# A change to a kernel

A Trainium2 kernel in Tile. Each change is traced through the code before it is run; then its result is given, and at the end why.

## The reference

~~~python
import numpy as np
import jax
import jax.numpy as jnp
def _softmax(x, axis=-1):
    return jax.nn.softmax(x, axis=axis)
def _gelu(x):
    return jax.nn.gelu(x, approximate=True)
def _silu(x):
    return jax.nn.silu(x)
def _sigmoid(x):
    return jax.nn.sigmoid(x)
def _layernorm(x, axis=-1, eps=1e-05):
    m = jnp.mean(x, axis=axis, keepdims=True)
    v = jnp.var(x, axis=axis, keepdims=True)
    return (x - m) / jnp.sqrt(v + eps)
def _scatter_add(tgt, idx, src, axis=0):
    return tgt.at[idx].add(src)
def _segment_sum(src, seg, n):
    return jax.ops.segment_sum(src, seg, n)
kernel_name = 'mk_gnn_preln_d2_gnn_r8_844b83'
def setup_inputs(seed: int=0):
    np.random.seed(seed)
    _w = jnp.asarray
    def _rec_inputs():
        import jax
        import jax.numpy as jnp
        _gk = jax.random.key(seed)
        x = -0.0002117 + 1 * jax.random.normal(jax.random.fold_in(_gk, 1), (6250, 512), jnp.float32)
        src = jax.random.randint(jax.random.fold_in(_gk, 2), (100000,), 0, 6250, jnp.int32)
        dst = jnp.minimum((6250 * jax.random.uniform(jax.random.fold_in(_gk, 3), (100000,)) ** 2.0).astype(jnp.int32), 49999)
        _o = jnp.argsort(dst, stable=True)
        src = src[_o]
        dst = dst[_o]
        edge_attr_8 = jax.random.uniform(jax.random.fold_in(_gk, 13), (100000, 8), jnp.float32, 0.0, 1)
        return (x, src, dst, edge_attr_8)
    x, src, dst, edge_attr_8 = _rec_inputs()
    def _L0_gnn_setup():
        import jax, jax.numpy as jnp
        import numpy as np
        N = 6250
        E = 100000
        IN_DIM = 512
        OUT_DIM = 64
        NUM_HEADS = 8
        NEG_SLOPE = 0.2
        key = jax.random.key(seed)
        ks = jax.random.split(key, 8)
        feat = jax.random.normal(ks[0], (N, IN_DIM), dtype=jnp.float32)
        dist = jax.random.uniform(ks[1], (E, NUM_HEADS), dtype=jnp.float32)
        src = jax.random.randint(ks[2], (E,), 0, N, dtype=jnp.int32)
        dst = jax.random.randint(ks[3], (E,), 0, N, dtype=jnp.int32)
        W = jax.random.normal(ks[4], (NUM_HEADS * OUT_DIM, IN_DIM), dtype=jnp.float32) / np.sqrt(IN_DIM)
        b = jax.random.normal(ks[5], (NUM_HEADS * OUT_DIM,), dtype=jnp.float32) * 0.01
        w_att_src = jax.random.normal(ks[6], (NUM_HEADS, OUT_DIM), dtype=jnp.float32)
        w_att_dst = jax.random.normal(ks[7], (NUM_HEADS, OUT_DIM), dtype=jnp.float32)
        return {'feat': feat, 'dist': dist, 'src': src, 'dst': dst, 'W': W, 'b': b, 'w_att_src': w_att_src, 'w_att_dst': w_att_dst}
    _L0_gnn_all = _L0_gnn_setup()
    _L0_gnn_in = {k: v for k, v in _L0_gnn_all.items() if k in ('W', 'b', 'w_att_src', 'w_att_dst')}
    del _L0_gnn_all
    def _L1_gnn_setup():
        import jax, jax.numpy as jnp
        import numpy as np
        N_NODES = 1250
        N_EDGES = 20000
        IN_DIM = 512
        OUT_DIM = 512
        LN_EPS = 1e-05
        key = jax.random.key(seed)
        k_x, k_src, k_ws, k_wn = jax.random.split(key, 4)
        x = jax.random.normal(k_x, (N_NODES, IN_DIM), dtype=jnp.float32)
        edge_src = jax.random.randint(k_src, (N_EDGES,), 0, N_NODES, dtype=jnp.int32)
        edge_dst = jnp.repeat(jnp.arange(N_NODES, dtype=jnp.int32), N_EDGES // N_NODES)
        deg = jnp.full((N_NODES,), float(N_EDGES // N_NODES), dtype=jnp.float32)
        scale = 1.0 / np.sqrt(IN_DIM)
        W_self = jax.random.normal(k_ws, (OUT_DIM, IN_DIM), dtype=jnp.float32) * scale
        W_neigh = jax.random.normal(k_wn, (OUT_DIM, IN_DIM), dtype=jnp.float32) * scale
        bias = jnp.zeros((OUT_DIM,), dtype=jnp.float32)
        gamma = jnp.ones((OUT_DIM,), dtype=jnp.float32)
        beta = jnp.zeros((OUT_DIM,), dtype=jnp.float32)
        return {'x': x, 'edge_src': edge_src, 'edge_dst': edge_dst, 'deg': deg, 'W_self': W_self, 'W_neigh': W_neigh, 'bias': bias, 'gamma': gamma, 'beta': beta}
    _L1_gnn_all = _L1_gnn_setup()
    _L1_gnn_in = {k: v for k, v in _L1_gnn_all.items() if k in ('W_self', 'W_neigh', 'bias', 'gamma', 'beta')}
    del _L1_gnn_all
    return {'x': x, 'src': src, 'dst': dst, 'edge_attr_8': edge_attr_8, 'L0_gnn_W': _L0_gnn_in['W'], 'L0_gnn_b': _L0_gnn_in['b'], 'L0_gnn_w_att_src': _L0_gnn_in['w_att_src'], 'L0_gnn_w_att_dst': _L0_gnn_in['w_att_dst'], 'L1_gnn_W_self': _L1_gnn_in['W_self'], 'L1_gnn_W_neigh': _L1_gnn_in['W_neigh'], 'L1_gnn_bias': _L1_gnn_in['bias'], 'L1_gnn_gamma': _L1_gnn_in['gamma'], 'L1_gnn_beta': _L1_gnn_in['beta']}
def reference(x, src, dst, edge_attr_8, L0_gnn_W, L0_gnn_b, L0_gnn_w_att_src, L0_gnn_w_att_dst, L1_gnn_W_self, L1_gnn_W_neigh, L1_gnn_bias, L1_gnn_gamma, L1_gnn_beta):
    import jax
    import jax.numpy as jnp
    def _L0_gnn_ref(feat, dist, src, dst, W, b, w_att_src, w_att_dst):
        import jax, jax.numpy as jnp
        import numpy as np
        N = 6250
        E = 100000
        IN_DIM = 512
        OUT_DIM = 64
        NUM_HEADS = 8
        NEG_SLOPE = 0.2
        h = jax.nn.leaky_relu(feat @ W.T + b, negative_slope=NEG_SLOPE)
        h = h.reshape(N, NUM_HEADS, OUT_DIM)
        e_src = jnp.sum(h * w_att_src, axis=-1)
        e_dst = jnp.sum(h * w_att_dst, axis=-1)
        e = jax.nn.leaky_relu(e_src[src] + e_dst[dst], negative_slope=NEG_SLOPE)
        m = jax.ops.segment_max(e, dst, num_segments=N)
        ex = jnp.exp(e - m[dst])
        s = jax.ops.segment_sum(ex, dst, num_segments=N)
        a = ex / s[dst] * dist
        msg = h[src] * a[:, :, None]
        out = jax.ops.segment_sum(msg, dst, num_segments=N)
        return out.reshape(N, NUM_HEADS * OUT_DIM)
    def _L1_gnn_ref(x, edge_src, edge_dst, deg, W_self, W_neigh, bias, gamma, beta):
        import jax, jax.numpy as jnp
        import numpy as np
        N_NODES = 1250
        N_EDGES = 20000
        IN_DIM = 512
        OUT_DIM = 512
        LN_EPS = 1e-05
        n = x.shape[0]
        h_self = jnp.einsum('nd,od->no', x, W_self)
        neigh_sum = jax.ops.segment_sum(x[edge_src], edge_dst, num_segments=n)
        neigh_mean = neigh_sum / jnp.maximum(deg, 1.0)[:, None]
        h_neigh = jnp.einsum('nd,od->no', neigh_mean, W_neigh)
        h = h_self + h_neigh + bias
        mu = jnp.mean(h, axis=-1, keepdims=True)
        var = jnp.mean(jnp.square(h - mu), axis=-1, keepdims=True)
        h = (h - mu) * jax.lax.rsqrt(var + LN_EPS)
        return h * gamma + beta
    deg = jnp.maximum(jax.ops.segment_sum(jnp.ones(dst.shape, jnp.float32), dst, num_segments=6250), 1.0)
    h = jnp.maximum(_layernorm(x, axis=-1), 0.0)
    x = x + _L0_gnn_ref(h, edge_attr_8, src, dst, L0_gnn_W, L0_gnn_b, L0_gnn_w_att_src, L0_gnn_w_att_dst)
    h = jnp.maximum(_layernorm(x, axis=-1), 0.0)
    x = x + _L1_gnn_ref(h, src, dst, deg, L1_gnn_W_self, L1_gnn_W_neigh, L1_gnn_bias, L1_gnn_gamma, L1_gnn_beta)
    return x
_drawn_inputs = setup_inputs
def setup_inputs(seed=0):
    import zlib
    import numpy as np
    out = dict(_drawn_inputs(seed))
    spreads = {'L1_gnn_bias': (0.0, 0.1), 'L1_gnn_gamma': (1.0, 0.2), 'L1_gnn_beta': (0.0, 0.1)}
    factors = {'L0_gnn_b': 8.0}
    for name, (base, spread) in spreads.items():
        noise = np.random.default_rng([zlib.crc32(name.encode()), seed]).standard_normal(out[name].shape)
        drawn = base * np.exp(spread * noise) if base else spread * noise
        out[name] = jnp.asarray(drawn.astype(out[name].dtype))
    for name, factor in factors.items():
        out[name] = (out[name] * factor).astype(out[name].dtype)
    return out
~~~

## The kernel

This version passes the check below. Parts that the changes do not touch are left out, as marked.

~~~python
from contextlib import ExitStack
import concourse.bass as bass
import concourse.tile as tile
from concourse import mybir
from concourse.bass import ds
from concourse._compat import with_exitstack
FT = mybir.dt.float32
FR = mybir.dt.float32r
I32 = mybir.dt.int32
AF = mybir.ActivationFunctionType
OP = mybir.AluOpType
AX = mybir.AxisListType
N, D, E, H = 6250, 512, 100000, 8
NT = 49
NP = 57 * 128
SPARE = 49
NQ = 4
NL = 196
ES = NL * 128
T = 3
NW = 66
# ... lines 22 to 30 left out
LATES = 7
# ... lines 32 to 39 left out
def gnn_kernel(ctx, tc, x, srcp, dstp, attrp, wt0, b0, wsrc, wdst, wts, wtn, bias1, gamma1, beta1, out):
    nc = tc.nc
    V, A, G, S, P = nc.vector, nc.scalar, nc.gpsimd, nc.sync, nc.tensor
    order = ExitStack()
    order.enter_context(tc.manual_schedule())
    def dram(name, shape, dt=FT):
        return nc.dram_tensor(name, shape, dt, kind="Internal").ap()
    h0_d = dram("h0_d", [NT * 128, RW])
    ed_d = dram("ed_d", [NT * 128, H])
# ... lines 49 to 51 left out
    h1_d = dram("h1_d", [NP, D])
    con = ctx.enter_context(tc.tile_pool(name="con", bufs=1))
    m_ = [0]
    ps = ctx.enter_context(tc.tile_pool(name="ps", bufs=1, space=bass.MemoryType.PSUM))
    def bank(tag, bufs=1):
        if tag == "m":
            m_[0] ^= 1
            tag, bufs = ("b", "f")[m_[0]], 1
        return ps.tile([128, 512], FT, name="ps_" + tag, tag=tag, bufs=bufs)
# ... lines 61 to 64 left out
    def step(gen):
        return next(gen, None)
    pro = ExitStack()
    wp = pro.enter_context(tc.tile_pool(name="wp", bufs=1))
    A.preload_act_table_set("natural_log_exp_and_others")
    jp = wp.tile([128, 128], I32, name="jp")
    G.iota(jp, pattern=[[1, 128]], base=0, channel_multiplier=-1)
# ... lines 72 to 74 left out
    G.iota(iota, pattern=[[1, 256]], base=0, channel_multiplier=0, allow_small_or_imprecise_dtypes=True)
# ... lines 76 to 82 left out
    V.tensor_reduce(diag[:, 0:H], ident[:, 0:NQ * H].rearrange("p (q c) -> p c q", q=NQ), axis=AX.X, op=OP.add)
    V.tensor_copy(diag[:, H:H + 1], diag[:, 0:1])
    qm = con.tile([128, NQ], FT, name="qm")
    V.tensor_reduce(qm, ident[:, 0:NQ * H].rearrange("p (q c) -> p q c", q=NQ), axis=AX.X, op=OP.add)
    rhsf = []
    for i in range(2):
        t_ = con.tile([128, H + 1], FT, name=f"rhsf{i}")
        V.tensor_copy(t_, diag)
        rhsf.append(t_)
    exs = []
    for i in range(2):
        t_ = con.tile([128, T, NQ, H + 1], FT, name=f"ex{i}")
        V.memset(t_, 1.0)
        exs.append(t_)
    edb = []
    for i in range(6):
        t_ = con.tile([128, NQ * H], FT, name=f"edb{i}")
        G.memset(t_, 0.0)
        edb.append(t_)
# ... lines 102 to 104 left out
    def pad_rows():
        zrow = wp.tile([128, D + 16], FT, name="zrow")
        G.memset(zrow, 0.0)
        a, n = divmod(NP - N, 128)
# ... lines 109 to 114 left out
    ones2 = con.tile([2, 128], FR, name="ones2")
    V.tensor_copy(ones2, ones[0:2, :])
    def load_rows(tmp, src, eng=A):
        b2 = tmp.tile([128, D], FT, name="tmp_b")[0:2]
        eng.dma_start(b2, bass.AP(tensor=src.tensor, offset=src.offset, ap=[[0, 2], [1, D]]))
        return b2
    def split_rows(keep, tmp, b2, name, eng=V):
        hi = tmp.tile([128, D], FR, name="tmp_hi")[0:2]
# ... lines 123 to 126 left out
        rows = keep.tile([2, D], FR, name=name + "_rows")
# ... lines 128 to 130 left out
    def load_weight(tmp, w, name, eng=A):
        raw = tmp.tile([128, 4, D], FT, name=name + "_raw", bufs=1)
# ... lines 133 to 135 left out
    def split_weight(keep, raw, name, engs=(V, V, V, V)):
        hi = keep.tile([128, 4, D], FR, name=name + "_whi")
        lo = keep.tile([128, 4, D], FR, name=name + "_wlo")
        for k in range(4):
            A.activation(hi[:, k], raw[:, k], AF.Copy)
            engs[k].tensor_tensor(out=lo[:, k], in0=raw[:, k], in1=hi[:, k].bitcast(FT), op=OP.subtract)
        return hi, lo
    def rstd_of(pool, var, width, name, dest=None, n=None):
        n = n or width
        v, y, t_ = (pool.tile([128, width], FT, name=name + "_" + c)[:, 0:n] for c in "vyt")
        V.tensor_scalar(v, var, EPS, None, op0=OP.add)
        yield
        A.activation(y, v, AF.Ln)
        A.activation(y, y, AF.Exp, scale=-0.5)
        yield
        V.tensor_tensor(out=t_, in0=y, in1=y, op=OP.mult)
        yield
        V.tensor_tensor(out=t_, in0=t_, in1=v, op=OP.mult)
        yield
        V.tensor_scalar(t_, t_, -0.5, 1.5, op0=OP.mult, op1=OP.add)
        yield
        dest = y if dest is None else dest
        V.tensor_tensor(out=dest, in0=y, in1=t_, op=OP.mult)
        yield
        return dest
    idx = con.tile([128, NQ, NL], I32, name="idx")
# ... lines 162 to 172 left out
    dpool = pro.enter_context(tc.tile_pool(name="dpool", bufs=2))
    tmp = pro.enter_context(tc.tile_pool(name="tmp", bufs=1))
# ... lines 175 to 179 left out
    def load_x(g):
        n, t0 = sizes[g], first[g]
        xg[g] = dpool.tile([128, 5, D], FT, name="xg", bufs=4)
# ... lines 183 to 189 left out
    for i, w in enumerate((wsrc, wdst)):
        S.dma_start(watt[:, i], bass.AP(tensor=w.tensor, offset=w.offset, ap=[[0, 128], [1, D]]))
    load_x(3)
    ip = pro.enter_context(tc.tile_pool(name="ip", bufs=1))
    bqi = ip.tile([128, 3], I32, name="bqi")
    S.dma_start(bqi, bass.AP(tensor=dstp.tensor, offset=dstp.offset + 1 + E // 4, ap=[[0, 128], [E // 4, 3]]),
# ... lines 196 to 208 left out
    def i_convert():
        A.activation(dnf, dn, AF.Copy)
        yield
        A.activation(dpf, dp, AF.Copy)
# ... lines 213 to 240 left out
    def i_load():
        for q in range(NQ):
            sreg[q] = 0 if q == 0 else S.value_load(sint[0:1, q:q + 1], min_val=0, max_val=E)
            for t_, src, o in ((sn, srcp, 0), (dnn, dstp, 1), (dpp, dstp, 0)):
                S.dma_start(t_[:, q], src[ds(sreg[q] + o, ES)].rearrange("(f p e) -> p f e", p=98, e=128))
# ... lines 246 to 262 left out
    def i_float():
        for a_, b_ in ((dnnf, dnn), (snf, sn), (dppf, dpp)):
            for q in range(0, NQ, 2):
                A.activation(a_[:, q:q + 2], b_[:, q:q + 2], AF.Copy)
                yield
    dstt = ip.tile([128, NQ, NL], FT, name="dstt")
    def i_turn(srcs, dest, f):
# ... lines 270 to 273 left out
        A.activation(dest[:, :, f * 98:f * 98 + 98], pv, AF.Copy)
        yield
    def i_pen():
        pen = ip.tile([98, NQ, 2, 128], FT, name="pen_n")
        G.tensor_tensor(out=pen, in0=dnnf, in1=dppf, op=OP.subtract)
        yield
        yield
        G.tensor_scalar(pen, pen, 0.0, -BIG, op0=OP.is_gt, op1=OP.mult)
# ... lines 282 to 313 left out
    def i_rel():
        w = NW - 1
        for q in range(NQ):
            p_, q2 = divmod(q, 2)
            G.tensor_tensor(out=dsr[:, 0:w, p_, :, q2], in0=dstt[:, q, 0:w * T].rearrange("p (w j) -> p w j", j=T),
                            in1=bbs[:, q, 0:w].unsqueeze(2).to_broadcast([128, w, T]), op=OP.subtract)
            G.tensor_tensor(out=dsr[:, w, p_, 0:1, q2], in0=dstt[:, q, w * T:w * T + 1], in1=bbs[:, q, w:w + 1],
                            op=OP.subtract)
            yield
    def i_shift():
        for q in range(NQ):
            p_, q2 = divmod(q, 2)
            r = slice(64 * q2, 64 * q2 + 64)
# ... lines 327 to 341 left out
    sl = {}
    def i_slot1():
        G.iota(sl_at, pattern=[[SB, 10], [1, SA_]], base=S0, channel_multiplier=0, allow_small_or_imprecise_dtypes=True)
        G.iota(spare, pattern=[[0, 16], [1, 8]], base=SPARE, channel_multiplier=0, allow_small_or_imprecise_dtypes=True)
# ... lines 346 to 369 left out
        V.tensor_reduce(km[:, 0:1], kc, axis=AX.X, op=OP.max)
# ... lines 371 to 373 left out
        V.tensor_scalar(late, pcol[0:R], float(NT), 1000.0, op0=OP.is_ge, op1=OP.mult)
# ... lines 375 to 377 left out
        sl.update(rk=rk, key=key, jk=jk)
        yield
        yield
    def i_slot2():
        p = bank("s")
        P.transpose(p[0:R, 0:R], sl["key"].to_broadcast([R, R]), ident[0:R, 0:R])
        yield
        pos = ip.tile([R, 1], FT, name="pos")
        V.tensor_scalar(sl["jk"][:, 0:R], p[0:R, 0:R], sl["key"], 0.0, op0=OP.is_lt, op1=OP.add, accum_out=pos)
# ... lines 387 to 391 left out
        P.matmul(p2[0:R, 0:2], pm, sl["rk"], start=True, stop=True)
# ... lines 393 to 397 left out
        sl.update(rs=rs, u=u)
        yield
        yield
    def i_slot3():
        p = bank("s")
        P.transpose(p[0:R, 0:R], sl["u"].to_broadcast([R, R]), ident[0:R, 0:R])
# ... lines 404 to 416 left out
        V.tensor_tensor(out=r50[:, 0:1], in0=sl["rs"][:, 0:1], in1=r50[:, 1:2], op=OP.subtract)
# ... lines 418 to 424 left out
        sl.update(tm=tm)
        yield
    def i_flag():
# ... lines 428 to 438 left out
        V.tensor_reduce(f[:, 1:2], wn.rearrange("p q w -> p (q w)"), axis=AX.X, op=OP.max)
# ... lines 440 to 442 left out
        V.tensor_reduce(f[:, 2:3], d4, axis=AX.X, op=OP.min)
# ... lines 444 to 450 left out
        V.tensor_reduce(f[:, 3:4], d4, axis=AX.X, op=OP.max)
        V.tensor_scalar(f[:, 3:4], f[:, 3:4], float(ES), None, op0=OP.is_gt)
        V.tensor_scalar(f[:, 4:5], sl["tm"][0:1, NT - 1:NT], float(NS), None, op0=OP.is_ge)
# ... lines 454 to 458 left out
        V.tensor_reduce(f[:, 5:6], br[:, :, 0:n], axis=AX.XY, op=OP.max)
        V.tensor_reduce(f[:, 6:7], f[:, 0:6], axis=AX.X, op=OP.max)
# ... lines 461 to 465 left out
    def tables():
# ... lines 467 to 472 left out
        for f in range(2):
            yield from i_turn(snf, idx, f)
# ... lines 475 to 478 left out
    def stats(t):
# ... lines 480 to 484 left out
        if by_act(t):
            junk = dpool.tile([128, D], FT, name="junk_a", bufs=1)
            A.activation(junk, xg[g][:, i], AF.Copy, scale=-1.0 / D, accum_out=av[:, i, 0:1])
            A.activation(junk, xg[g][:, i], AF.Square, bias=av[:, i, 0:1], accum_out=av[:, i, 1:2])
# ... lines 489 to 503 left out
    def product(pt, hi, lo, whi_, wlo_, last, stop=False):
        for k in range(4):
            for a_, w_ in ((hi, whi_), (hi, wlo_), (lo, whi_)):
                P.matmul(pt, a_[:, k], w_[:, k], start=not last[0], stop=stop and k == 3 and w_ is whi_ and a_ is lo)
                last[0] = True
    def norm(t):
        g, i = where[t]
        st["hn", t] = hn = dpool.tile([128, D], FT, name="hn")
        A.activation(hn, xg[g][:, i], AF.Identity, scale=rsg[g][:, i:i + 1], bias=nbg[g][:, i:i + 1])
    def turn(t):
# ... lines 514 to 517 left out
        hi = dpool.tile([128, 4, 128], FR, name="hi", bufs=4)
        A.activation(hi.rearrange("p k n -> p (k n)"), pt, AF.Relu)
        lo = dpool.tile([128, 4, 128], FR, name="lo", bufs=4)
# ... lines 521 to 523 left out
    def multiply(t):
        hi, lo = st.pop(("hl", t))
        pm = bank_w()
        last = [False]
        product(pm, hi, lo, whi, wlo, last)
        P.matmul(pm, ones2, brow0, start=False, stop=True)
        st["pm", t] = pm
    def mult(t):
        pm = st.pop(("pm", t))
        raw = dpool.tile([128, D], FT, name="raw")
        A.activation(raw, pm, AF.Copy)
        hr = dpool.tile([128, RW + H], FT, name="hr", bufs=5)
        V.scalar_tensor_tensor(hr[:, 0:D], raw, 0.2, raw, op0=OP.mult, op1=OP.max)
        pr = dpool.tile([128, 2, D], FT, name="pr", bufs=3)
        (G if t < NT - 2 else V).tensor_tensor(out=pr, in0=hr[:, None, 0:D].to_broadcast([128, 2, D]), in1=watt, op=OP.mult)
        st["pr", t] = (pr, hr)
    def heads(t):
        pr, hr = st.pop(("pr", t))
        V.tensor_reduce(hr[:, D:RW + H], pr.rearrange("p a (h d) -> p (a h) d", d=64), axis=AX.X, op=OP.add)
        S.dma_start(h0_d[t * 128:(t + 1) * 128, :], hr[:, 0:RW])
        S.dma_start(ed_d[t * 128:(t + 1) * 128, :], hr[:, RW:RW + H])
    def run(gen):
        for _ in gen:
            pass
# ... lines 548 to 556 left out
    brow0 = split_rows(wp, tmp, b0_2, "b0", G)
# ... lines 558 to 576 left out
    for t in range(NT):
        if t + 3 < NT:
# ... lines 579 to 582 left out
        if t + 2 < NT:
            turn(t + 2)
        fill(3)
        if 2 <= t < NT:
            heads(t - 2)
        fill(3)
        if 0 < t < NT:
            multiply(t)
            mult(t)
            if t >= NT - 2:
                heads(t)
        for _ in range(3 if t == 0 else 2):
            if seen < min(NT, t + LEAD) and where[seen][0] in xg:
# ... lines 596 to 598 left out
        if t > 5:
            step(pads)
        if 1 <= t < NT - 3:
            step(tb)
        if t % 2 and 30 <= t < NT - 3:
            step(tb)
# ... lines 605 to 614 left out
    kp = ctx.enter_context(tc.tile_pool(name="kp", bufs=1))
    keep = kp.tile([128, LATES + 1, D], FT, name="keep")
    lay0 = ExitStack()
    gp = lay0.enter_context(tc.tile_pool(name="gp", bufs=1))
    penb = [gp.tile([NQ * H, T * 128 + 1], FT, name=f"penb{i}") for i in range(4)]
    gbuf = gp.tile([128, NB, NQ, T, RW], FT, name="gbuf")
    lp = lay0.enter_context(tc.tile_pool(name="lp", bufs=2))
    GT, ES_, OHs, OHTs, PEN, AT, ZP, E_, PB, ET, MF, MR, NX, EX, AA, WS, WC, CS, FP, FD, RS, F9, SA, AP_ = ({} for _ in range(24))
    breg = {}
    def njof(k):
        return T if k < NW - 1 else 1
# ... lines 626 to 630 left out
    def gather(k):
        GT[k] = g_ = gbuf[:, k % NB]
        tiles = [(q, j) for q, j in TILES if j < njof(k)]
        if k >= NW - 3:
            tiles.sort(key=lambda t: t[1])
        for q, j in tiles:
            c = k * T + j
            G.indirect_dma_start(out=g_[:, q, j, :], out_offset=None, in_=h0_d,
                                 in_offset=bass.IndirectOffsetOnAxis(ap=idx[:, q, c:c + 1], axis=0))
    def attr_turn(k, h):
        c, kk = divmod(k, CH)
# ... lines 642 to 645 left out
                AT[c] = lp.tile([128, H, NQ * CH * T], FT, name="at")
# ... lines 647 to 653 left out
    def attr_copy(k, h):
        if h in AP_:
            pv = AP_.pop(h)
            A.activation(AT[k // CH + 1][:, h:h + 4, 0:pv.shape[2]], pv, AF.Copy)
    def ed_tile(k, p):
        return edb[k // GRP[1] % 3 if p == 0 else 3 + k % 3]
    def load_edges(k):
        n = njof(k) * 128
        for p in (1, 0):
# ... lines 663 to 665 left out
            for q2 in range(2):
                S.dma_start(eb[64 * q2:64 * q2 + 64, (2 * p + q2) * H:(2 * p + q2 + 1) * H], ed_d[ds(base(k, 2 * p + q2), M), :])
        PEN[k] = pn = penb[k % 4]
        S.dma_start(pn[:, 0:n + 1], pen_d[:, k * T * 128:k * T * 128 + n + 1])
    def onehot(k, bufs=5):
        nj = njof(k)
        OHs[k] = oh = lp.tile([128, 2, T, 2, M], FT, name="oh", bufs=bufs)
# ... lines 673 to 681 left out
    def carry_sel(k, dt=FT):
# ... lines 683 to 685 left out
    def front_turn(k, p):
# ... lines 687 to 689 left out
        for j in range(njof(k)):
            P.transpose(pt[:, j * 128:j * 128 + 128], OHs[k][:, p, j].rearrange("e b n -> e (b n)"), ident)
    def front_copy(k, p):
        n = njof(k) * 128
        A.activation(OHTs[k][:, p, 0:n], FP.pop((k, p))[:, 0:n], AF.Copy)
    def front_dst(k):
        n = njof(k) * 128
# ... lines 697 to 700 left out
    def parts(k, i):
        return range(0, min(LA, njof(k))) if i == 0 else range(LA, njof(k))
# ... lines 703 to 707 left out
    def soft_pick(k, i):
        js = parts(k, i)
        if js:
            ES_[k, i] = es = lp.tile([128, (LA, T - LA)[i], NQ * H], FT, name=f"es{i}")
            A.activation(es[:, 0:len(js)].rearrange("p j (q h) -> p j q h", q=NQ),
                         GT[k][:, :, js[0]:js[-1] + 1, D:RW].rearrange("p q j h -> p j q h"), AF.Copy)
    def soft_copy(k):
        n = njof(k) * 128
        E_[k] = e = lp.tile([NQ * H, T * 128], FT, name="e")
        A.activation(e[:, 0:n], ZP[k][0:NQ * H, 0:n], AF.Copy)
    def max_before(k):
        n = njof(k) * 128
# ... lines 720 to 722 left out
    def max_ahead(k):
        n = min(LA, njof(k)) * 128
        NX[k] = nx = lp.tile([NQ * H, LA * 128], FT, name="nx", bufs=1)
        V.tensor_tensor_scan(nx[:, n - 1::-1], PEN[k][:, n:0:-1], ZP[k][0:NQ * H, n - 1::-1], ms[0:NQ * H], op0=OP.add,
                             op1=OP.max)
    def max_all(k):
        n = njof(k) * 128
# ... lines 730 to 734 left out
    def soft_turn(k, i):
# ... lines 736 to 739 left out
        for j in range(njof(k)):
            P.transpose(pb[:, i, j], src[:, j * 128:j * 128 + 128], ident[0:NQ * H, 0:NQ * H])
    def soft_back(k):
        ET[k] = t_ = lp.tile([128, 2, T * NQ * H], FT, name="et")
        w = njof(k) * NQ * H
        A.activation(t_[:, :, 0:w], PB[k][:, 0:2 * T * NQ * H].rearrange("p (i w) -> p i w", i=2)[:, :, 0:w], AF.Copy)
        E_.pop(k)
    def leaky(k):
        w = njof(k) * NQ * H
        t_ = ET[k][:, :, 0:w]
        pb = PB.pop(k)[:, 0:2 * T * NQ * H].rearrange("p (i w) -> p i w", i=2)[:, :, 0:w]
        V.scalar_tensor_tensor(t_, pb, 0.2, t_, op0=OP.mult, op1=OP.max)
    def soft_sub(k):
        e, m = (ET[k][:, i, 0:njof(k) * NQ * H] for i in range(2))
        V.tensor_tensor(out=e, in0=e, in1=m, op=OP.subtract)
    def soft_exp(k):
        nj = njof(k)
        EX[k] = ex = exs[k % 2]
        e = ET.pop(k)[:, 0].rearrange("p (j q h) -> p j q h", j=T, q=NQ)
        A.activation(ex[:, 0:nj, :, 0:H], e[:, 0:nj], AF.Exp)
    def weigh(k):
        nj = njof(k)
        AA[k] = aa = c_aa[:, k % 2 * 96:k % 2 * 96 + 96].rearrange("p (j q h) -> p j q h", j=T, q=NQ)
        c, kk = divmod(k, CH)
        nt = min(CH * T, NL - c * CH * T)
        at = AT[c][:, :, 0:NQ * nt].rearrange("p h (q t) -> p t q h", q=NQ)
# ... lines 766 to 777 left out
    def fac_exp(k):
        A.activation(FD[k][:, 3:4], FD[k][:, 2:3], AF.Exp)
    def fac_rows(k):
        RS[k] = rs = lp.tile([NQ * H, 256], FT, name="rsel", bufs=1)
# ... lines 782 to 797 left out
    def rescale(k):
        f9 = F9.pop(k)
        WC[k] = wc = lp.tile([128, 2, AW], FT, name="wc", bufs=1)
# ... lines 801 to 807 left out
    def message(k, p, i):
        if i < njof(k) - (njof(k) == T and not (p and k in IDLE)):
            eng = G if p and i and k in IDLE else V
            q = slice(2 * p, 2 * p + 2)
            x4 = GT[k][:, q, i, 0:D].rearrange("p b (h d) -> p b h d", h=H)
            eng.tensor_tensor(out=x4, in0=x4, in1=(AA if eng is V else A2)[k][:, i, q].unsqueeze(3).to_broadcast([128, 2, H, D // H]),
                              op=OP.mult)
    def message_part(k):
        if njof(k) == T:
            x3 = GT[k][:, 0, T - 1, 0:D // 2].rearrange("p (h d) -> p h d", d=D // H)
            V.tensor_tensor(out=x3, in0=x3, in1=AA[k][:, T - 1, 0, 0:H // 2].unsqueeze(2).to_broadcast([128, H // 2, D // H]),
                            op=OP.mult)
    def message_act(k, p, i):
        if njof(k) == T and p and k in IDLE:
            if i == 0:
                message(k, p, T - 1)
        elif njof(k) == T:
            q2, h0 = divmod(4 * i, H)
            for h in range(h0, h0 + 4):
                x_ = GT[k][:, 2 * p + q2, T - 1, h * 64:h * 64 + 64]
                A.activation(x_, x_, AF.Copy, scale=A2[k][:, T - 1, 2 * p + q2, h:h + 1])
    def add_up(k, p, j):
        if j >= njof(k):
            return
        oh, ex, g_ = OHs[k], EX[k], GT[k]
# ... lines 833 to 837 left out
        for q2 in range(2):
            r = slice(64 * q2, 64 * q2 + 64)
            P.matmul(w[r, :], oh[:, p, j, q2], g_[:, 2 * p + q2, j, 0:D], start=(j == 0), stop=False, skip_group_check=True)
        for q2 in range(2):
            r = slice(64 * q2, 64 * q2 + 64)
            P.matmul(sv[r, p], oh[:, p, j, q2], ex[:, j, 2 * p + q2], start=(j == 0 and p == 0), stop=False,
                     skip_group_check=True)
    def finish(k, p):
# ... lines 846 to 851 left out
        if p:
            GT.pop(k)
    def evac(k, p):
# ... lines 855 to 857 left out
        A.activation(WS[k][:, p, 0:D], w, AF.Copy)
        if p:
            A.activation(WS[k][:, :, D:AW], sv, AF.Copy)
# ... lines 861 to 864 left out
    def store(k, p, acc, width):
        for q2 in range(2):
            q = 2 * p + q2
            if k % GRP[q] == GRP[q] - 1 or k == NW - 1:
                i_ = S.dma_start(acc[ds(base(k, q), M), :], WS[k][64 * q2:64 * q2 + 64, p, 0:width])
# ... lines 870 to 883 left out
    def slot_load(s, r=None):
# ... lines 885 to 888 left out
        sx = lp.tile([128, D], FT, name="sx", bufs=3) if s + 1 != LATE[0] else keep[:, LATES]
        S.dma_start(sx, x[ds(r, 128), :])
        SA[s] = (r, sa, sx)
    def residual(s, sa, sx, engs=(V, V)):
# ... lines 893 to 899 left out
        engs[1].tensor_tensor(out=sx, in0=sx, in1=sa[:, 0:D], op=OP.add)
        yield
    def slot_run(s, engs=(V, V)):
        r, sa, sx = SA.pop(s)
# ... lines 904 to 907 left out
        yield from residual(s, sa, sx, engs)
        s6 = lp.tile([128, 6], FT, name="s6_0")
        V.bn_stats(s6, sx)
# ... lines 911 to 917 left out
        A.activation(sx, sx, AF.Relu, scale=y, bias=slc[:, s, 10:11])
        if s + 1 == LATE[0]:
            DONE.append((r, sx))
        else:
            S.dma_start(h1_d[ds(r, 128), :], sx)
# ... lines 923 to 926 left out
    """.split()]
# ... lines 928 to 931 left out
    def when(k, f, *a):
        if 0 <= k < NW:
            f(k, *a)
# ... lines 935 to 945 left out
    LATE = list(range(NS - LATES, NS))
    STEPS = dict(
        FT0=(4, front_turn, 0), FT0c=(4, front_copy, 0), FT1=(3, front_turn, 1), FT1c=(3, front_copy, 1),
        FD=(3, front_dst), ECa=(3, soft_pick, 0), SSa=(3, soft_src, 0), ECb=(2, soft_pick, 1), SSb=(2, soft_src, 1), EZ=(2, soft_copy), SCF=(2, max_before), NX=(2, max_ahead),
# ... lines 950 to 955 left out
        A00=(0, add_up, 0, 0), A01=(0, add_up, 0, 1), A02=(0, add_up, 0, 2),
        A10=(0, add_up, 1, 0), A11=(0, add_up, 1, 1), A12=(0, add_up, 1, 2), C0=(0, finish, 0), C1=(0, finish, 1),
        EV0=(0, evac0), EV1=(-1, evac1), OH=(4, onehot), CS=(0, later(carry_sel)))
    STEPS.update({f"H{p}{i}": (0, message_act, p, i) for p in range(2) for i in range(4) if p or i})
    ORDER = """
    FT1 D1a S S S D0a S D0b H10 A00 CS H11 TE H02 EV1 NX S H01 SCR S D0c A01 RESC TM H03 ECb AT0 FL FT1c SSb OH A10 A02
    S FDf D1b H12 FX RH L CM LM EZ H13 SUB C0 EXP AT0c RS AT1 PF SCF A11 AT1c FT0 S S S F9a A12 FD F9b ECa S SSa S EV0
    FT0c AA S C1
    """.split()
    def late_x(i):
        ROW[LATE[i]] = r = S.value_load(tab[0:1, LATE[i]:LATE[i] + 1], min_val=0, max_val=NP - 128)
        S.dma_start(keep[:, i], x[ds(r, 128), :])
    last = none()
    ROW = {}
    for k in range(-4, NW + 1):
        sl_ = slot_run(slot(k - 3)) if slot(k - 3) is not None and slot(k - 3) not in LATE else none()
        c, kk = divmod(k, CH)
        when(k + 4, load_edges)
# ... lines 974 to 977 left out
        for name in ORDER:
            if name[0:2] == "AT":
                (attr_copy if name[3:] else attr_turn)(k, 4 * int(name[2]))
            elif name == "S":
                step(sl_)
            elif name == "L":
                step(last)
            else:
                d, f, *a = STEPS[name]
                when(k + d, f, *a)
# ... lines 988 to 990 left out
        last = sl_
        if k >= -1:
            when(k + NB, gather)
    late_sa = gbuf[:, (NW - 4) % NB].rearrange("p q j r -> p (q j r)")[:, 0:LATES * AW].rearrange("p (i c) -> p i c", c=AW)
    for i, s_ in enumerate(LATE):
        S.dma_start(late_sa[:, i], acc0_d[ds(ROW[s_], 128), :])
    run(last)
    for r, hs in DONE:
        S.dma_start(h1_d[ds(r, 128), :], hs)
    DONE.clear()
    lmv = lp.tile([128, LATES, 2], FT, name="lmv", bufs=1)
    LHALF = (range(0, 4), range(4, LATES))
    def late_part(i):
        return slc[:, LATE[i[0]]:LATE[i[-1]] + 1]
    def late_ones(i):
        c = late_part(i)[:, :, 0:H + 1]
        V.tensor_scalar(c, late_sa[:, i[0]:i[-1] + 1, D:AW], 1.0, None, op0=OP.max)
        V.reciprocal(c, c)
    def late_mult(i):
        sa = late_sa[:, i]
        if i % 3 == 2:
            for h in range(H):
                c = slice(h * 64, h * 64 + 64)
                A.activation(sa[:, c], sa[:, c], AF.Copy, scale=slc[:, LATE[i], h:h + 1])
        else:
            step(residual(LATE[i], sa, keep[:, i], (G, G)))
    def late_add(i):
        (V if i in (0, 1, 3, 6) else G).tensor_tensor(out=keep[:, i], in0=keep[:, i], in1=late_sa[:, i, 0:D], op=OP.add)
    def late_stats(i):
        s6 = lp.tile([128, 6], FT, name="s6_0")
        V.bn_stats(s6, keep[:, i])
        V.bn_aggr(lmv[:, i], s6)
    def late_scales(i):
        c, mv = late_part(i), lmv[:, i[0]:i[-1] + 1]
        yield from rstd_of(lp, mv[:, :, 1], LATES, "lt", c[:, :, 9], n=len(i))
        V.scalar_tensor_tensor(c[:, :, 10], mv[:, :, 0], -1.0, c[:, :, 9], op0=OP.mult, op1=OP.mult)
    def late_relu(i):
        sa, c = late_sa[:, i], slc[:, LATE[i]]
        A.activation(sa[:, 0:D], keep[:, i], AF.Relu, scale=c[:, 9:10], bias=c[:, 10:11])
        apart(S.dma_start(h1_d[ds(ROW[LATE[i]], 128), :], sa[:, 0:D]), LATE[i], late0)
    one, two = LHALF
    late_ones(one)
    for i in (0, 1, 3, 2):
        late_mult(i)
    late_ones(two)
    late_mult(5)
    late_add(0)
    late_stats(0)
    late_add(1)
    late_mult(4)
    late_add(2)
    late_stats(1)
    late_add(3)
    late_mult(6)
    late_stats(3)
    late_stats(2)
    a = late_scales(one)
    step(a)
    step(a)
    late_add(4)
    late_add(5)
    late_add(6)
    step(a)
    step(a)
    late_stats(4)
    run(a)
    for i in one:
        late_relu(i)
    late_stats(6)
    late_stats(5)
    run(late_scales(two))
    for i in two:
        late_relu(i)
# ... lines 1064 to 1078 stand in the diff
        raws = [load_weight(tmp, w, n_, S) for w, n_ in ((wts, "ws1"), (wtn, "wn1"))]
        b1_2 = load_rows(tmp, bias1, S)
        gb = wp1.tile([128, 2, D], FT, name="gb")
        for i, v in enumerate((gamma1, beta1)):
            S.dma_start(gb[:, i], bass.AP(tensor=v.tensor, offset=v.offset, ap=[[0, 128], [1, D]]))
        for k in range(3):
            gather1(k)
        wsh, wsl = split_weight(wp1, raws[0], "ws1")
        wnh, wnl = split_weight(wp1, raws[1], "wn1")
        rows1 = split_rows(wp1, tmp, b1_2, "b1")
    lp = lay1.enter_context(tc.tile_pool(name="lp1", bufs=2))
    WS.clear()
    HL = {}
    s_ = [0]
    def bank_s():
        s_[0] = (s_[0] + 1) % 3
        return bank("s") if s_[0] == 0 else bank("w", 2)
    def add_up1(k, p, j):
        if j >= njof(k):
            return
        if j == 0:
            BK[p] = bank_s()
        for q2 in range(2):
            P.matmul(BK[p][64 * q2:64 * q2 + 64, :], OHs[k][:, p, j, q2], GT[k, p][:, q2, j, :], start=(j == 0),
                     stop=False, skip_group_check=True)
    def finish1(k, p):
        w = BK.pop(p)
        if k:
            for part in HL.pop((k - 1, p)):
                P.matmul(w, CS[k][:, p], part, start=False, stop=True, skip_group_check=True)
        BK[k, p] = w
        GT.pop((k, p))
        if p:
            OHs.pop(k)
            CS.pop(k, None)
    def evac1_(k, p):
        if p == 0:
            WS[k] = lp.tile([128, 2, D], FT, name="ws")
        A.activation(WS[k][:, p], BK.pop((k, p)), AF.Copy)
        store(k, p, acc1_d, D)
        if p:
            WS.pop(k - 2, None)
    def carry_split(k, p):
        hi = lp.tile([128, D], FR, name=f"chi{p}", bufs=1)
        lo = lp.tile([128, D], FR, name=f"clo{p}", bufs=1)
        V.tensor_copy(hi, WS[k][:, p])
        V.tensor_tensor(out=lo, in0=WS[k][:, p], in1=hi.bitcast(FT), op=OP.subtract)
        HL[k, p] = (hi, lo)
    def slot1_load(s, r=None):
        if r is None:
            r = S.value_load(tab[0:1, s:s + 1], min_val=0, max_val=NP - 128)
        s0 = lp.tile([128, D], FT, name="s0_1")
        S.dma_start(s0, acc0_d[ds(r, 128), 0:D])
        sx = lp.tile([128, D], FT, name="sx1", bufs=4)
        S.dma_start(sx, x[ds(r, 128), :])
        SA[s] = (r, s0, sx)
    OWN = {}
    def own_load(s):
        r = S.value_load(tab[0:1, s:s + 1], min_val=0, max_val=NP - 128)
        hs = lp.tile([128, D], FT, name="hs")
        S.dma_start(hs, h1_d[ds(r, 128), :])
        SA[s] = (r, hs)
    def own_place(s):
        n = s - LATE[0]
        return own1[:, n] if n >= 0 else keep[:, LATES] if n == -1 else attrs[:, (n + 3) * D:(n + 4) * D]
    def own_run(s):
        r, hs = SA.pop(s)
        pt = turn_on(hs, "t")
        yield
        yield
        hi, lo = parts_of(0)
        halves(pt, hi, lo)
        yield
        pm = bank("m", 2)
        product(pm, hi, lo, wsh, wsl, [False])
        P.matmul(pm, ones2, rows1, start=False, stop=True)
        yield
        yield
        OWN[s] = own = own_place(s)
        A.activation(own, pm, AF.Copy)
        yield
    def parts_of(i):
        return [lp.tile([128, 4, 128], FR, name=f"{n_}{i}", bufs=1) for n_ in ("hi", "lo")]
# ... lines 1162 to 1166 left out
    def halves(pt, hi, lo):
        A.activation(hi.rearrange("p k n -> p (k n)"), pt, AF.Copy)
        V.tensor_tensor(out=lo.rearrange("p k n -> p (k n)"), in0=pt, in1=hi.rearrange("p k n -> p (k n)").bitcast(FT),
                        op=OP.subtract)
    def slot1_pre(s):
        r, s0, sx = SA.pop(s)
        yield from residual(s, s0, sx)
        if s in OWN:
            SA[s] = (r, None, sx)
            yield
            return
        hs = lp.tile([128, D], FT, name="hs")
        A.activation(hs, sx, AF.Relu, scale=slc[:, s, 9:10], bias=slc[:, s, 10:11])
        SA[s] = (r, hs, sx)
        yield
    def slot1_sums(s):
        r, hs, sx = SA.pop(s)
        sa = lp.tile([128, D], FT, name="sa")
        S.dma_start(sa, acc1_d[ds(r, 128), :])
        SA[s] = (r, hs, sx, sa)
    def slot1_mean(s):
        sa = SA[s][3]
        if s not in OWN:
            A.activation(sa, sa, AF.Copy, scale=slc[:, s, 8:9])
    def slot1_run(s):
        r, hs, sx, sa = SA.pop(s)
        pts, parts = [], []
        for src, tag in ((hs, "t"), (sa, "z")):
            if src is not None:
                pts.append(turn_on(src, tag))
            yield
        for i, pt in enumerate(pts):
            parts.append(parts_of(i))
            halves(pt, *parts[-1])
        yield
        pm = bank("m", 2)
        last = [False]
        if s not in OWN:
            product(pm, *parts[0], wsh, wsl, last)
        yield
        product(pm, *parts[-1], wnh, wnl, last, s in OWN)
        if s not in OWN:
            P.matmul(pm, ones2, rows1, start=False, stop=True)
        yield
        if s in OWN:
            o = lp.tile([128, D], FT, name="o1")
            V.scalar_tensor_tensor(o, pm, slc[:, s, 8:9], OWN[s], op0=OP.mult, op1=OP.add)
            pm = o
        s6 = lp.tile([128, 6], FT, name="s6_1")
        V.bn_stats(s6, pm)
        yield
        mv = lp.tile([128, 2], FT, name="mv_1")
        V.bn_aggr(mv, s6)
        yield
        y = yield from rstd_of(lp, mv[:, 1:2], 1, "s1")
        nb = lp.tile([128, 1], FT, name="nb1")
        V.scalar_tensor_tensor(nb, mv[:, 0:1], -1.0, y, op0=OP.mult, op1=OP.mult)
        yield
        o = pm if s in OWN else lp.tile([128, D], FT, name="o1")
        A.activation(o, pm, AF.Identity, scale=y, bias=nb)
        eng = G if LATE[0] - 2 <= s < LATE[0] else V
        eng.tensor_tensor(out=sx, in0=sx, in1=gb[:, 1], op=OP.add)
        yield
        eng.tensor_tensor(out=o, in0=o, in1=gb[:, 0], op=OP.mult)
        eng.tensor_tensor(out=o, in0=o, in1=sx, op=OP.add)
        DONE.append((r, o))
        yield
    def put_out():
        for r, o in DONE:
            S.dma_start(out[ds(r, 128), :], o)
# ... lines 1237 to 1252 stand in the diff
        G.tensor_tensor(out=LT[i]["sx"], in0=LT[i]["sx"], in1=gb[:, 1], op=OP.add)
    def late_turn(i):
        v = LT[i]
        v["hi"], v["lo"] = parts_of(i % 2)
        v["pt"] = pt = bank("tz"[i % 2])
        for k in range(4):
            P.transpose(pt[:, k * 128:k * 128 + 128], v["y"][:, k * 128:k * 128 + 128], ident)
        A.activation(v["hi"].rearrange("p k n -> p (k n)"), pt, AF.Copy)
    def late_low(i):
        v = LT[i]
        V.tensor_tensor(out=v["lo"].rearrange("p k n -> p (k n)"), in0=v["pt"],
                        in1=v["hi"].rearrange("p k n -> p (k n)").bitcast(FT), op=OP.subtract)
    def late_product(i):
        v = LT[i]
        v["pm"] = bank("w", 2)
        product(v["pm"], v["hi"], v["lo"], wnh, wnl, [False], True)
    def late_stats(i):
        if not 0 <= i < NLATE:
            return
        v = LT[i]
        V.scalar_tensor_tensor(v["y"], v["pm"], slc[:, v["s"], 8:9], OWN[v["s"]], op0=OP.mult, op1=OP.add)
        yield True
        s6 = small.tile([128, 6], FT, name="s6_1")
        V.bn_stats(s6, v["y"])
        yield True
        v["mv"] = mv = small.tile([128, 2], FT, name="mv_1")
        V.bn_aggr(mv, s6)
        v["rs"] = small.tile([128, 1], FT, name="rs1")
        v["gen"] = rstd_of(small, mv[:, 1:2], 1, "s1", v["rs"])
        yield True
        step(v["gen"])
        yield True
    def late_root(i):
        step(LT[i]["gen"])
    def late_newton(i):
        if not 0 <= i < NLATE:
            return
        v = LT[i]
        for _ in v["gen"]:
            yield True
        nb = small.tile([128, 1], FT, name="nb1")
        V.scalar_tensor_tensor(nb, v["mv"][:, 0:1], -1.0, v["rs"], op0=OP.mult, op1=OP.mult)
        v["nb"] = nb
        yield True
    def late_norm(i):
        v = LT[i]
        A.activation(v["y"], v["y"], AF.Identity, scale=v["rs"], bias=v["nb"])
    def late_end(i):
        v = LT.pop(i)
        (V if i == NLATE - 1 else G).tensor_tensor(out=v["y"], in0=v["y"], in1=gb[:, 0], op=OP.mult)
        (V if i > 2 else G).tensor_tensor(out=v["y"], in0=v["y"], in1=v["sx"], op=OP.add)
        apart(S.dma_start(out[ds(v["r"], 128), :], v["y"]), v["s"], late1)
    def late(f, i):
        if 0 <= i < NLATE:
            f(i)
    breg.clear()
    for k in range(5):
        for q in range(NQ):
            base(k, q)
    def at(w, f):
        if slot(w) is not None:
            return f(slot(w))
        return none()
    free = [k for k in range(1, NW) if slot(k - 2) is None]
# ... lines 1317 to 1322 stand in the diff
            own_load(own_at[k + 1])
# ... lines 1324 to 1360 stand in the diff
    k = NW - 1
    sl_ = early(k - 2, slot1_run)
    evac1_(k - 1, 0)
    carry_split(k - 1, 0)
    evac1_(k - 1, 1)
    early(k - 1, slot1_sums)
    early(k - 2, slot1_mean)
    carry_split(k - 1, 1)
    for p in range(2):
        for j in range(T):
            add_up1(k, p, j)
        finish1(k, p)
        evac1_(k, p)
    for i in range(NLATE):
        late_sums(i)
    step(sl_)
    step(last)
    step(sl_)
    step(last)
    step(sl_)
    run(ends)
    put_out()
    step(last)
    step(sl_)
    step(sl_)
    for i in range(NLATE):
        late_beta(i)
    for i in range(-1, NLATE + 4):
        late(late_turn, i + 1)
        late(late_norm, i - 4)
        late(late_low, i + 1)
        late(late_product, i)
        late(late_root, i - 2)
        if i < 1:
            for _ in range(2 if i < 0 else 9):
                step(last)
        if i < 2:
            for _ in range(0 if i < 0 else 9 if i < 1 else 9):
                step(sl_)
        if i == 1:
            put_out()
        a, b = late_stats(i - 1), late_newton(i - 3)
        while step(a) or step(b):
            step(b)
        late(late_end, i - 4)
    lay1.close()
    order.close()
    lp = ctx.enter_context(tc.tile_pool(name="lp2", bufs=2))
    fv = nc.values_load(flag[0:1, 0:1], min_val=0, max_val=1)
    with tc.If(fv > 0):
        NE = -(-E // 128)
        mx_d = dram("mx_d", [NT * 128, H])
        rows = lp.tile([128, AW], FT, name="grow", bufs=1)
        V.memset(rows, 0.0)
        low = lp.tile([128, H], FT, name="glow", bufs=1)
        V.memset(low, -BIG)
        with tc.For_i(0, NT * 128, 128) as r:
            S.dma_start(acc0_d[ds(r, 128), :], rows)
            S.dma_start(acc1_d[ds(r, 128), :], rows[:, 0:D])
            S.dma_start(mx_d[ds(r, 128), :], low)
        def fetch(dest, table, ix):
            G.indirect_dma_start(out=dest, out_offset=None, in_=table,
                                 in_offset=bass.IndirectOffsetOnAxis(ap=ix, axis=0))
        def put(table, ix, src):
            G.indirect_dma_start(out=table, out_offset=bass.IndirectOffsetOnAxis(ap=ix, axis=0), in_=src, in_offset=None)
        def ends(r):
            ix = lp.tile([128, 2], I32, name="gix")
            S.dma_start(ix[:, 0:1], srcp[ds(r, 128)].rearrange("(p o) -> p o", o=1), allow_slow_non_contiguous=True)
            S.dma_start(ix[:, 1:2], dstp[ds(r + 1, 128)].rearrange("(p o) -> p o", o=1), allow_slow_non_contiguous=True)
            V.tensor_scalar(ix[:, 1:2], ix[:, 1:2], NT * 128 - 1, None, op0=OP.min)
            df = lp.tile([128, 1], FT, name="gdf")
            V.tensor_copy(df, ix[:, 1:2])
            pt = bank("t")
# ... lines 1434 to 1456 left out
        with tc.For_i(0, NE * 128, 128) as r:
            ix, eq = ends(r)
# ... lines 1459 to 1463 left out
            for h in range(H):
# ... lines 1465 to 1467 left out
                V.tensor_reduce(mh[:, h:h + 1], et, axis=AX.X, op=OP.max)
# ... lines 1469 to 1472 left out
        with tc.For_i(0, NE * 128, 128) as r:
            ix, eq = ends(r)
# ... lines 1475 to 1479 left out
            A.activation(ms_[:, D:D + H], e, AF.Exp)
# ... lines 1481 to 1488 left out
        with tc.For_i(0, NT * 128, 128) as r:
            slot_load(NS, r)
            run(slot_run(NS))
        with tc.For_i(0, NE * 128, 128) as r:
            ix, eq = ends(r)
            hg = lp.tile([128, D], FT, name="ghh")
            fetch(hg, h1_d, ix[:, 0:1])
            add_rows(acc1_d, ix, eq, hg, D)
        with tc.For_i(0, NT * 128, 128) as r:
            slot_load(NS, r)
            run(slot_run(NS))
            slot1_load(NS, r)
            run(slot1_pre(NS))
            slot1_sums(NS)
            slot1_mean(NS)
            run(slot1_run(NS))
            put_out()
_INS = ["x", "srcp", "dstp", "attrp", "wt0", "b0", "wsrc", "wdst", "wts", "wtn", "bias1", "gamma1", "beta1"]
def layout(x, src, dst, edge_attr_8, L0_gnn_W, L0_gnn_b, L0_gnn_w_att_src, L0_gnn_w_att_dst, L1_gnn_W_self,
# ... lines 1508 to 1511 left out
    return dict(
# ... lines 1513 to 1531 left out
~~~

## The check

Each version is built for the chip and then run in the instruction-level simulator with its race detector on. The run must end, and the outputs must be finite and agree with the reference within bounds. A version can fail by a data race, a semaphore race, a deadlock, NaN or inf, wrong values, a read of memory that it has not written, or a refusal by the build. The simulator fills memory that was never written with NaN and refuses most reads of bytes that still belong to an earlier tile. Tile gives a tile its slot at its first write; tiles of one tag take their slots in the order in which the code first writes them, while other ready work may be reordered; a deadlock over slots is found when the kernel is built. The race detector takes semaphore waits and drains, with what follows from them, as order. Queue order serves between TensorE's matmuls and transposes, except in the row-tile case below; on another engine it does not order a compute instruction's write after an earlier compute instruction's read, whatever the distance. It also counts as data races, when nothing orders them, two engines on one PSUM bank and 32-partition quadrant, reads included; two matmuls from different row tiles of one tiling mode into one bank and quadrant; and two Pool instructions in which different Q7 cores both read or both write the same 16 partitions, the cores being counted from each operand's start partition. A wait on an engine's compute instruction covers its earlier compute instructions. Most reads of SBUF or PSUM bytes last written under another tensor's name are refused, padding included.

## Change 1, to the kernel above

~~~diff
--- before.py
+++ after.py
@@ -1064,15 +1064,15 @@
     lay0.close()
     def gather1(k):
         for p in range(2):
-            GT[k, p] = g_ = g1.tile([128, 2, T, D], FT, name="g")
+            GT[k, p] = g_ = ring[:, (2 * k + p) % 5]
             for j in range(njof(k)):
-                for q2 in range(2):
+                for q2 in (1, 0):
                     c = k * T + j
                     G.indirect_dma_start(out=g_[:, q2, j, :], out_offset=None, in_=h1_d[0:NT * 128, :],
                                          in_offset=bass.IndirectOffsetOnAxis(ap=idx[:, 2 * p + q2, c:c + 1], axis=0))
     lay1 = ExitStack()
     wp1 = ctx.enter_context(tc.tile_pool(name="wp1", bufs=1))
-    g1 = lay1.enter_context(tc.tile_pool(name="gp1", bufs=5))
+    ring = lay1.enter_context(tc.tile_pool(name="gp1", bufs=1)).tile([128, 5, 2, T, D], FT, name="g")
     own1 = wp1.tile([128, LATES, D], FT, name="own1")
     small = lay1.enter_context(tc.tile_pool(name="small1", bufs=5))
     with tc.tile_pool(name="raw1", bufs=1) as tmp:
@@ -1237,16 +1237,11 @@
         DONE.clear()
     NLATE = len(LATE)
     LT = {}
-    PIECES = []
-    def piece():
-        if not PIECES:
-            t_ = g1.tile([128, 2, T, D], FT, name="g")
-            PIECES.extend(t_[:, j // T, j % T] for j in range(2 * T))
-        return PIECES.pop(0)
+    PIECES = [ring[:, (2 * NW + i // (2 * T)) % 5, i % (2 * T) // T, i % T] for i in range(NLATE)]
     def late_sums(i):
         s = LATE[i]
         r = S.value_load(tab[0:1, s:s + 1], min_val=0, max_val=NP - 128)
-        y, sx = piece(), keep[:, i]
+        y, sx = PIECES[i], keep[:, i]
         S.dma_start(y, acc1_d[ds(r, 128), :])
         LT[i] = dict(s=s, r=r, y=y, sx=sx)
     def late_beta(i):
@@ -1317,6 +1312,13 @@
     own_at = dict(zip(free, [*LATE, *range(NS - LATES - 3, NS - LATES)]))
     def early(w, f):
         return at(w, f) if slot(w) not in LATE else none()
+    STEPS1 = dict(EV0=(-1, evac1_, 0), CS0=(-1, carry_split, 0), EV1=(-1, evac1_, 1), CS1=(-1, carry_split, 1), OH=(1, onehot, 3),
+                  SEL=(1, carry_sel, FR), C0=(0, finish1, 0), C1=(0, finish1, 1))
+    STEPS1.update({f"A{p}{j}": (0, add_up1, p, j) for p in range(2) for j in range(T)})
+    SLOTS1 = dict(MEAN=(-2, slot1_mean), SUMS=(-1, slot1_sums))
+    ORDER1 = """
+    EV0 MEAN sl A00 en CS0 la en A01 en OH en la en A02 en C0 sl PUT EV1 SUMS A10 CS1 SEL A11 A12 sl PRE C1 la
+    """.split()
     last, ends = none(), none()
     for k in range(-1, NW - 1):
         if k + 1 in own_at:
@@ -1324,37 +1326,24 @@
         early(k, slot1_load)
         sl_ = own_run(own_at[k]) if k in own_at else early(k - 2, slot1_run)
         pre = early(k, slot1_pre)
-        when(k - 1, evac1_, 0)
-        early(k - 2, slot1_mean)
-        step(sl_)
-        when(k, add_up1, 0, 0)
-        step(ends)
-        when(k - 1, carry_split, 0)
-        step(last)
-        step(ends)
-        when(k, add_up1, 0, 1)
-        step(ends)
-        when(k + 1, onehot, 3)
-        step(ends)
-        step(last)
-        step(ends)
-        when(k, add_up1, 0, 2)
-        step(ends)
-        when(k, finish1, 0)
-        step(sl_)
-        run(ends)
-        put_out()
-        when(k - 1, evac1_, 1)
-        early(k - 1, slot1_sums)
-        when(k, add_up1, 1, 0)
-        when(k - 1, carry_split, 1)
-        when(k + 1, carry_sel, FR)
-        when(k, add_up1, 1, 1)
-        when(k, add_up1, 1, 2)
-        step(sl_)
-        run(pre)
-        when(k, finish1, 1)
-        step(last)
+        for name in ORDER1:
+            if name == "sl":
+                step(sl_)
+            elif name == "la":
+                step(last)
+            elif name == "en":
+                step(ends)
+            elif name == "PUT":
+                run(ends)
+                put_out()
+            elif name == "PRE":
+                run(pre)
+            elif name in SLOTS1:
+                d, f = SLOTS1[name]
+                early(k + d, f)
+            else:
+                d, f, *a = STEPS1[name]
+                when(k + d, f, *a)
         last, ends = sl_, last
         if k >= 0:
             when(k + 3, gather1)
~~~

### Trace

1. The diff, hunk by hunk.
 - Hunk 1a: `gather1` takes `ring[:, (2 * k + p) % 5]` instead of a fresh `g1.tile(..., name="g")`; SBUF only.
 - Hunk 1b: the inner loop runs `for q2 in (1, 0)`, which alters the order of the indirect DMAs on Pool.
 - Hunk 1c: pool `gp1` goes from `bufs=5` to `bufs=1`, with one tile `[128, 5, 2, T, D]`.
 - Hunk 2: `piece()` becomes the list `PIECES` of ring slices, and `late_sums` uses `PIECES[i]`.
 - Hunk 3: the tables `STEPS1`, `SLOTS1` and the string `ORDER1` are added.
 - Hunk 4: the body of the layer-1 loop walks `ORDER1` instead of listing the calls.

2. Space and shape of the ring. A piece is 2 * 3 * 512 * 4 = 12288 bytes per partition. Five of them are 61440, the same as five buffers before. `ring[:, s]` has shape `[128, 2, T, D]`, so `g_[:, q2, j, :]` and `GT[k, p][:, q2, j, :]` keep their shapes. `ring` is assigned before `for k in range(3): gather1(k)`, so the closure resolves. Nothing grows.

3. Hunk 1b. For each `(q2, j)`, both destination and index column `idx[:, 2 * p + q2, c:c + 1]` follow `q2`, so each block receives the same rows. The destinations of one pass are disjoint. The reversal is harmless.

4. Hunk 4 against the removed lines. The removed order is evac 0, mean, sl, A00, en, split 0, la, en, A01, en, onehot, en, la, en, A02, en, finish 0, sl, run ends and put_out, evac 1, sums, A10, split 1, carry_sel, A11, A12, sl, run pre, finish 1, la. `ORDER1` reads `EV0 MEAN sl A00 en CS0 la en A01 en OH en la en A02 en C0 sl PUT EV1 SUMS A10 CS1 SEL A11 A12 sl PRE C1 la`, entry for entry the same. Offsets: EV and CS at -1, OH and SEL at +1, MEAN at -2, SUMS at -1, all as before. `d, f, *a` rebinds plain names; `a` is assigned afresh in the late loop, and `late(f, i)` and `at(w, f)` have their own parameters. No difference arises here.

5. Hunk 2 index. 2 * NW = 132. For i = 0..5 the slice is 132 % 5 = 2, and for i = 6 it is 133 % 5 = 3. `i % (2 * T) // T` parses as (i % 6) // 3, giving 0,0,0,1,1,1,0; `i % T` gives 0,1,2,0,1,2,0. The seven pieces are distinct. Slice 2 was last gathered by n = 127, (63, 1), and slice 3 by n = 128, (64, 0), writing n for 2k + p. `late_sums` stands after every `add_up1`, so all readers precede these writes in the code. This part holds.

6. The central question: does any gather stand, in the code, ahead of the readers of the piece it replaces? Prologue: `for k in range(3): gather1(k)` issues n = 0, 1, 2, 3, 4, 5, that is six pieces into five slices.
 - (0,0) takes slice 0, (0,1) slice 1, (1,0) slice 2, (1,1) slice 3, (2,0) slice 4.
 - (2,1) has n = 5 and takes slice 0 again.
 The readers of (0,0) are `add_up1(0, 0, j)`, which first run in the loop trip k = 0, after the prologue. `GT[0, 0]` and `GT[2, 1]` are therefore the same bytes, and both are written before either is read.

7. How did the earlier form survive six pieces in five buffers? Each `g1.tile` was a separate tile. The sixth got its slot at its first write, which had to wait for the release of tile (0,0), and a release depends on all accessors of the tile, including the matmuls written later in the code. So the Pool gather of (2,1) waited for `add_up1(0, 0, ·)`. With a single tile there is no release between slices. Dependencies come from access history in code order: the second gather into slice 0 is a write after a write, and `P.matmul(..., GT[k, p][:, q2, j, :], ...)` is a read after the last write.

8. Could something else defer the (2,1) gather? `order.enter_context(tc.manual_schedule())` is open, and the calls are made straight from the prologue. No printed line puts a wait for TensorE there, and such a wait would be on an instruction not yet traced. The read in trip k = 0 therefore follows the second gather.

9. Values in trip k = 0. `add_up1(0, 0, j)` multiplies `OHs[0][:, 0, j, q2]`, the one-hot of window 0 in quarters 0 and 1, by `ring[:, 0, q2, j]`. That slice now holds rows gathered through `idx[:, 2 + q2, 6 + j]`, the sources of window 2 in quarters 2 and 3. The sums are of other nodes.

10. A middle trip. At the end of trip k the loop calls `when(k + 3, gather1)`, giving n = 2k + 6 and 2k + 7. The first lands on the slice of n = 2k + 1, that is (k, 1), already consumed in this trip. The second lands on the slice of n = 2k + 2, that is (k + 1, 0), to be read only in trip k + 1. At k = 30: gather (33, 1), n = 67, slice 2, overwrites (31, 0), n = 62, slice 2. So every p = 0 half is replaced before use.

11. Last trips. At k = 62, `gather1(65)` writes n = 130 to slice 0 and n = 131 to slice 1, for j = 0 only because `njof(65)` is 1. Slice 1 held (63, 0); its j = 0 blocks are replaced, the rest stays. (64, 0) in slice 3 was overwritten by nobody before its read, since n = 133 does not occur as a gather; likewise (65, 0). Every byte read has been written with finite h1 rows, so no NaN appears and no unwritten or foreign tile is read.

12. Race or hang instead? The ordering of the two gathers and the matmul is tracked on one tile, so semaphores cover it. The Trainium skill says, on its DMA page, that DMAs through one engine are unordered unless the completion semaphore is waited on; Tile emits those waits for the overlap on the tile. All dependencies on the ring point backwards in the code, so they form no cycle of their own.

13. Could the result still be mended? The `tc.If(fv > 0)` fallback recomputes the output only when the flag is set; the flag's lines are partly left out, and it tests index structure, not sums. Half of the neighbour sums (quarters 0 and 1, nearly all windows) go into `acc1_d` wrong, then through `wnh` and the norm into `out`. That is far above rounding.

14. Weighing. Hunks 2, 3, 4 and the q2 order hold. The ring of five with a lookahead of six overwrites (0,0) and each later (k+1,0) before its reader, on every schedule. No build refusal, race or hang is met ahead of it. The forecast is finite but wrong output.

Verdict before the run: it gives wrong values (chance of passing: 4 in 100).

### Result

The version gave wrong values.

~~~text
output 0 (6250, 512): relative error 7.162e-02 (under 2e-2 is asked for); farthest at (1509, 111): 1.9276067018508911 for -0.9867293834686279
~~~

## Trying a fix

Steps 6 and 10 found the fault, which the relative error 7.162e-02 on output 0, against 2e-2, confirms. A repair must keep each gather behind its slice's readers; calling it per piece, at most five ahead, does so without a sixth slice's 12288 bytes.

~~~diff
--- before.py
+++ after.py
@@ -1063,12 +1063,12 @@
         late_relu(i)
     lay0.close()
-    def gather1(k):
-        for p in range(2):
-            GT[k, p] = g_ = ring[:, (2 * k + p) % 5]
-            for j in range(njof(k)):
-                for q2 in (1, 0):
-                    c = k * T + j
-                    G.indirect_dma_start(out=g_[:, q2, j, :], out_offset=None, in_=h1_d[0:NT * 128, :],
-                                         in_offset=bass.IndirectOffsetOnAxis(ap=idx[:, 2 * p + q2, c:c + 1], axis=0))
+    def gather1(piece):
+        k, p = divmod(piece, 2)
+        GT[k, p] = g_ = ring[:, piece % 5]
+        for j in range(njof(k)):
+            for q2 in (1, 0):
+                c = k * T + j
+                G.indirect_dma_start(out=g_[:, q2, j, :], out_offset=None, in_=h1_d[0:NT * 128, :],
+                                     in_offset=bass.IndirectOffsetOnAxis(ap=idx[:, 2 * p + q2, c:c + 1], axis=0))
     lay1 = ExitStack()
     wp1 = ctx.enter_context(tc.tile_pool(name="wp1", bufs=1))
@@ -1082,6 +1082,6 @@
         for i, v in enumerate((gamma1, beta1)):
             S.dma_start(gb[:, i], bass.AP(tensor=v.tensor, offset=v.offset, ap=[[0, 128], [1, D]]))
-        for k in range(3):
-            gather1(k)
+        for piece in range(5):
+            gather1(piece)
         wsh, wsl = split_weight(wp1, raws[0], "ws1")
         wnh, wnl = split_weight(wp1, raws[1], "wn1")
@@ -1347,5 +1347,6 @@
         last, ends = sl_, last
         if k >= 0:
-            when(k + 3, gather1)
+            for piece in range(2 * k + 5, min(2 * k + 7, 2 * NW)):
+                gather1(piece)
     k = NW - 1
     sl_ = early(k - 2, slot1_run)
~~~

The prologue fills pieces 0 to 4, one per slice. Trip k then gathers 2k + 5 and 2k + 6 over 2k and 2k + 1, both already read by that trip's matmuls. Pieces 5 to 131 are each gathered once, since the bound 2 * NW stops at 132, and each before its own trip. The ring's space is unchanged, and the late slices 2 and 3 stay free. The remaining risk is a fault in the left-out lines that the wrong values hid; it looks small. Chance of passing: 91 in 100.

The patched version passed the check.

The run confirms that piece-by-piece gathers, at most five ahead of their readers, give right values; it was not made on a chip. The patch cures the fault and adds no wait beyond what five slices need. It keeps the ring, `PIECES`, `ORDER1` and the `q2` order, which no run tested alone. One issue point moves against the passing kernel: (k + 2, 1), which replaces (k, 0), was called at the end of trip k - 1 and is now called at the end of trip k, after the reader `A02`.

## Why change 1 failed

A slice of one tile may be written again in the code only after the last reader of its old rows, because access history orders what is traced and inserts no wait for a reader traced later. Before the change each piece was a tile of its own, whose first write waited for a slot. A chip would compute the same wrong sums, since the program itself overwrites the rows (not run).

The trace in hindsight. Step 6 decided it, and step 7 names what protected the passing kernel; both hold.

Step 10 is false in "every p = 0 half is replaced before use", and step 14 repeats it with "each later (k+1,0)": (64, 0) and (65, 0) survive, and (63, 0) loses only its j = 0 blocks, as step 11 itself counts.

Step 13's "Half of the neighbour sums" is right for edges only: the quarters are cut at multiples of E // 4, so quarters 0 and 1 hold half of the edges, but under the squared draw only about a quarter of the nodes (0.5 squared). Step 13 also rested on the partly left-out flag lines; the result shows that the fallback did not mend the output.

The patched version passed with hunks 2 and 3, the `q2` order and the `ORDER1` walk in place, which agrees with steps 3 to 5.

To carry over. When per-piece tiles of one tag become slices of a single tile, the wait for a slot's release goes with them; count the pieces written ahead of the first reader against the number of slices, in the prologue and in each trip.
